# Five-phase attention block: self, cross, GEGLU, second cross-attention, feed-forward

A Trainium2 kernel in raw Bass, and a series of changes to it. Each change is traced through the code, then its result is given.

The kernel takes 32 × 64 rows through five phases, `SELF`, `CROSS`, `GEGLU`, `CROSS2` and `FFN`, each in eight groups of 256 rows. TensorE does the matmuls and transposes into eight PSUM banks: three rotating `stage` banks, four in `scp` and one in `out0p`. ScalarE and VectorE copy or add the results out, with Exp and Gelu on ScalarE, maxima, shifts and reciprocals on VectorE, and part of the normalising on GpSimd. The engines run their own streams, each working ahead on the next groups, and meet only through semaphores. `Counts` replays the program to give most waits their values, and for most uses `stage_for` makes TensorE wait until the use three places earlier in `cnt.uses` has been copied out of the bank.

## The inputs

The reference program's inputs, by name, type and shape:

~~~text
x: float32 [32, 64, 128]
ctx_768: float32 [32, 64, 96]
L0_xattn_Wq1: float32 [128, 1024]
L0_xattn_Wk1: float32 [128, 1024]
L0_xattn_Wv1: float32 [128, 1024]
L0_xattn_Wo1: float32 [1024, 128]
L0_xattn_bo1: float32 [128]
L0_xattn_Wq2: float32 [128, 1024]
L0_xattn_Wk2: float32 [96, 1024]
L0_xattn_Wv2: float32 [96, 1024]
L0_xattn_Wo2: float32 [1024, 128]
L0_xattn_bo2: float32 [128]
L0_xattn_Wp: float32 [128, 1024]
L0_xattn_bp: float32 [1024]
L0_xattn_Wf: float32 [512, 128]
L0_xattn_bf: float32 [128]
L0_xattn_g1: float32 [128]
L0_xattn_b1: float32 [128]
L0_xattn_g2: float32 [128]
L0_xattn_b2: float32 [128]
L0_xattn_g3: float32 [128]
L0_xattn_b3: float32 [128]
L1_xattn_Wq: float32 [128, 128]
L1_xattn_bq: float32 [128]
L1_xattn_Wk: float32 [96, 128]
L1_xattn_bk: float32 [128]
L1_xattn_Wv: float32 [96, 128]
L1_xattn_bv: float32 [128]
L1_xattn_Wo: float32 [128, 128]
L1_xattn_bo: float32 [128]
L1_xattn_ln_g: float32 [128]
L1_xattn_ln_b: float32 [128]
L1_xattn_W1: float32 [128, 512]
L1_xattn_b1: float32 [512]
L1_xattn_W2: float32 [512, 128]
L1_xattn_b2: float32 [128]
~~~

## The kernel

This version passes the check below. Parts that the changes do not touch are left out, as marked.

~~~python
import concourse.bass as bass
from concourse import mybir
from contextlib import ExitStack
F32 = mybir.dt.float32
F32R = mybir.dt.float32r
ACT = mybir.ActivationFunctionType
ALU = mybir.AluOpType
AX = mybir.AxisListType
B, N, D, C = 32, 64, 128, 96
H, DH = 16, 64
H1 = D // H
FF = 4 * D
EPS = 1e-5
ROWS = 128
TILES = B * N // ROWS
T = 2
GB = T * ROWS // N
GR = T * ROWS
GROUPS = TILES // T
PAIRS = H // 2
BANK = 512
SELF, CROSS, GEGLU, CROSS2, FFN = range(5)
PHASES = 5
WARM_UP = 12
WITH_CTX = (CROSS, CROSS2)
PROJ_BY_DVE = (5, 7)
def copiers(kind, i):
    if kind == "proj":
        return (0, 1) if i in PROJ_BY_DVE else (1, 0)
    if kind == "val":
        return 1, 1
    if kind == "av":
        return (1, 0) if i % 2 == 0 else (0, 1)
    if kind in ("x", "qk", "at", "up1", "pt"):
        return 1, 0
    return 0, 1
class Step:
# ... lines 38 to 45 left out
    def before(self):
        if self.first > 0:
            return Step(self.phase, self.first - 1, self.turn, self.turns)
        return Step(SELF, GROUPS - 1) if self.phase == CROSS else None
    def is_group(self, phase, first):
        return self.turn is None and self.phase == phase and self.first == first
    def at(self, scale, offset=0):
        if self.turn is None:
            return self.first * scale + offset
        return self.turn * (2 * scale) + (self.first * scale + offset)
class Counts:
# ... lines 57 to 65 left out
    def tick(self, name, key, n=1):
        self.total[name] = self.total.get(name, 0) + n
        self.value[(name, *key)] = self.total[name]
    def use(self, kind, p, g, i=0, staged=True):
        self.tick("full", (kind, p, g, i))
        for name, n in zip(("act", "dve"), copiers("up1" if kind == "up" and p == FFN else kind, i)):
            self.tick(name, (kind, p, g, i), n)
        if staged:
            self.uses.append((kind, p, g, i))
    def x(self, p, g):
        if p != CROSS2:
            for name in ("stats", "mean", "rstd", "biased"):
                self.tick(name, (p, g))
            if p in (SELF, CROSS) or (p == GEGLU and g < 2):
                self.tick("centred", (p, g))
            if p == FFN:
                self.tick("summed2", (p, g))
        self.tick("normed", (p, g))
        if p != CROSS2:
            self.tick("high", (p, g))
            self.tick("rest", (p, g))
        if p in WITH_CTX:
            self.tick(f"ctx{g % 2}", (p, g), 16)
            self.tick("ctx_turned", (p, g))
        self.use("x", p, g)
# ... lines 91 to 100 left out
    def qk(self, p, g):
        self.use("qk", p, g)
        self.tick("masked", (p, g))
    def group(self, p, g):
# ... lines 105 to 122 left out
            for i in (2, 3):
                self.use("av", p, g, i)
            self.tick("out0", (p, g))
            self.tick("added", (p, g))
        elif p == CROSS2:
            last = one.phase != CROSS2
            if g > 0:
                for i in (2, 3):
                    self.use("pt", p, g - 1, i)
            if not last:
                self.qk(p, g + 1)
                self.use("v", p, g + 1)
                if two.phase == CROSS2:
                    self.x(two.phase, two.first)
            self.tick("scores", (p, g))
            for t in range(T):
                self.softmax(p, g, t)
            for i in (0, 1):
                self.use("pt", p, g, i)
            if g > 0:
                self.use("at", p, g - 1)
                self.use("wo", p, g - 1)
            if not last and two.phase == FFN:
                self.x(two.phase, two.first)
            for name in ("out0", "norm", "atted"):
                self.tick(name, (p, g))
            if last:
                for i in (2, 3):
                    self.use("pt", p, g, i)
                self.p(one.phase, one.first, (0, 1))
                self.x(two.phase, two.first)
                self.use("at", p, g)
                self.p(one.phase, one.first, (2, 3))
                self.use("wo", p, g)
        else:
            if one:
# ... lines 159 to 183 left out
    def at(self, name, step, *rest, kind=None):
        head = (name,) if kind is None else (name, kind)
        tail = rest if kind is None else (rest or (0,))
        return self.linear(lambda g: self.value[(*head, step.phase, g, *tail)], step)
# ... lines 188 to 191 left out
def attention_blocks(nc, w, out):
    cnt = Counts()
    ctx = ExitStack()
    with ctx:
        def sb(name, shape, dt=F32):
            return ctx.enter_context(nc.sbuf_tensor(name, shape, dt))
        def ps(name, shape):
            return ctx.enter_context(nc.psum_tensor(name, shape, F32))
        def sem(name):
            return ctx.enter_context(nc.semaphore(name))
# ... lines 202 to 255 left out
        BIAS = 100
        FIRST_VECTORS = {G1: "L0_xattn_g1", B1_: "L0_xattn_b1", BIAS + BO1: "L0_xattn_bo1"}
        VECTORS = {G2: "L0_xattn_g2", B2_: "L0_xattn_b2", G3: "L0_xattn_g3", B3_: "L0_xattn_b3", G4: "L1_xattn_ln_g",
# ... lines 259 to 317 left out
        def each_group(eng, body, looks_far=False):
            for p in range(PHASES):
# ... lines 320 to 324 left out
                for g in range(lead):
                    body(Step(p, g))
                turns = (GROUPS - tail - lead) // 2
                with eng.Fori(0, turns) as turn:
                    body(Step(p, lead, turn, turns))
                    body(Step(p, lead + 1, turn, turns))
                for g in range(GROUPS - tail, GROUPS):
                    body(Step(p, g))
        def own_bank(kind, step):
            return kind == "down" or (kind == "up" and step.first >= 1) or \
                (kind == "x" and (step.first < 2 if step.phase == CROSS2 else step.first >= 2 and step.phase in (GEGLU, FFN)))
        def home(kind, step, i=0):
            if kind == "av" and i < 2:
                return scp[:, i, :]
            if not own_bank(kind, step):
                return stage[cnt.bank(kind, step, i)]
            if kind == "down":
                if step.is_group(GEGLU, GROUPS - 1):
                    return out0p
                return scp[:, 2 + step.parity, :]
            if kind == "x":
                return scp[:, 1, :]
            end = (cnt.start[("uses", step.phase, 0)] - 1) % 3
            return (stage[(end + 1) % 3], stage[(end + 2) % 3], out0p, stage[end])[i]
        def far(s):
            starts = s.turn is None and s.first == GROUPS - 1 and s.phase in (CROSS, CROSS2)
            three = s.ahead(3) if starts or s.phase in (GEGLU, FFN) else None
            return three if three and three.phase in (GEGLU, FFN) else None
        def masked_keys(s):
            return masked_k[:, s.parity, :, :].rearrange("p (b h) n -> p b h n", b=GB)
        def quarters(t):
# ... lines 356 to 378 left out
        def _(sp):
# ... lines 380 to 410 left out
            for p in WITH_CTX:
                for g in range(2):
                    if p == CROSS2:
                        sp.wait_ge(ctx_turned, cnt.at("ctx_turned", Step(CROSS, GROUPS - 2 + g)))
                    load_ctx(Step(p, g))
                with sp.Fori(0, GROUPS // 2 - 1) as turn:
                    for g in range(2):
                        sp.wait_ge(ctx_turned, cnt.at("ctx_turned", Step(p, g, turn, GROUPS // 2 - 1)))
                        load_ctx(Step(p, g + 2, turn, GROUPS // 2 - 1))
            o = out.rearrange("b n d -> (b n) d").rearrange("(t p) d -> p t d", p=ROWS)
            def store(step):
                sp.wait_ge(dve, cnt.at("dve", step, kind="down"))
                sp.dma_start(o[:, bass.ds(step.at(T), T), :],
                             row_slice(rows2, step, 0, T).rearrange("p (t d) -> p t d", d=D)).then_inc(stored, 16)
# ... lines 425 to 428 left out
            store(Step(FFN, GROUPS - 1))
            sp.wait_ge(stored, 16 * GROUPS)
        @block.tensor
        def _(pe):
            def stage_for(group, kind, step, i=0):
                n = cnt.uses.index((kind, step.phase, step.first, i))
                bank = home(kind, step, i)
                if own_bank(kind, step):
                    if kind == "up" and i == 3:
                        pe.wait_ge(dve, cnt.start_of("dve", group))
                    return bank
                if kind == "up" and i == 2 and step.is_group(GEGLU, 1):
                    pe.wait_ge(added, cnt.at("added", Step(CROSS, GROUPS - 1)))
                if group is not None and (group.phase in (GEGLU, FFN) or group.is_group(CROSS2, 0)):
                    into = n - cnt.start[("uses", group.phase, group.first)]
                    if into == 2 and cnt.uses[n - 3][0] != "down":
                        pe.wait_ge(dve, cnt.start_of("dve", group))
                    if into < 3:
                        return bank
                elif group is None and n < 3:
                    return bank
                kind, p, g, i = cnt.uses[n - 3]
                turn, turns = (group.turn, group.turns) if group is not None else (None, 1)
                a, v = copiers("up1" if kind == "up" and p == FFN else kind, i)
                if a:
                    pe.wait_ge(act, cnt.at("act", Step(p, g, turn, turns), i, kind=kind))
                if v:
                    pe.wait_ge(dve, cnt.at("dve", Step(p, g, turn, turns), i, kind=kind))
                return bank
            def keep_warm(bank, n):
                for _ in range(n):
                    nc.tensor.matmul(bank[:, 0:128], ident[:, :], ident[:, :], start=True, stop=True)
            def three(dst, weights, moving, start=True):
                (wh, wr), (mh, mr) = weights, moving
                nc.tensor.matmul(dst, wh, mh, start=start, stop=False)
                nc.tensor.matmul(dst, wh, mr, start=False, stop=False)
                return nc.tensor.matmul(dst, wr, mh, start=False, stop=True)
            def x_step(s, group):
                bank = stage_for(group, "x", s)
                pe.wait_ge(normed, cnt.at("normed", s))
                if s.phase in WITH_CTX:
                    pe.wait_ge(ctx_loaded[s.parity], cnt.at(f"ctx{s.parity}", s))
                    for t in range(T):
                        last = nc.tensor.transpose(bank[0:C, GR + t * ROWS:GR + (t + 1) * ROWS],
                                                   ctx_in[s.parity][:, t, :], ident[:, :])
                    last.then_inc(ctx_turned, 1)
                for t in range(T):
                    last = nc.tensor.transpose(bank[:, t * ROWS:(t + 1) * ROWS], xn[:, t, :], ident[:, :])
                last.then_inc(full, 1)
            def proj_step(s, group, which=range(8)):
                if which[0] == 0:
                    pe.wait_ge(rest, cnt.at("rest", s))
                for i in which:
                    if s.is_group(SELF, 0) and i % 2 == 0:
                        pe.wait_ge(rest_self, 1 + i // 2)
                    if s.is_group(CROSS, 0) and i % 4 == 0:
                        pe.wait_ge(rest_cross, 1 + i // 4)
                    weights, moving, k = ((wq_s, src[s.parity], D), (wk_s, keys_of(s), kdim[s.phase]))[i // 4]
                    bank = stage_for(group, "proj", s, i)
                    for e in range(2):
                        a = 2 * (i % 4) + e
                        last = three(bank[:, e * GR:(e + 1) * GR],
                                     [m[0:k, a * 128:(a + 1) * 128] for m in weights[s.phase]],
                                     [m[0:k, :] for m in moving])
                    last.then_inc(full, 1)
            def p_step(s, group, which=range(4)):
                par = s.parity
                if s.phase == CROSS2:
                    qk_step(s, group)
                    v_step(s, group)
                    return
                if which[0] == 0:
                    pe.wait_ge(rest, cnt.at("rest", s))
                if s.turn is None and s.first == 0 and which[0] == 0:
                    pe.wait_ge(rest_w, 1 if s.phase == GEGLU else 2)
                for i in which:
                    bank = stage_for(group, "up", s, i)
                    if s.phase == GEGLU:
                        three(bank[:, 0:GR], [m[:, i * 128:(i + 1) * 128] for m in wp_s], [m[:, :] for m in src[par]])
                        last = three(bank[:, GR:2 * GR], [m[:, FF + i * 128:FF + (i + 1) * 128] for m in wp_s],
                                     [m[:, :] for m in src[par]])
                    else:
                        last = three(bank[:, 0:GR], [m[:, i * 128:(i + 1) * 128] for m in w1_s],
                                     [m[:, :] for m in src[par]])
                    last.then_inc(full, 1)
# ... lines 514 to 529 left out
            def scores_step(s, t):
                if t == 0:
                    pe.wait_ge(act, cnt.at("act", s, 7, kind="proj"))
                    pe.wait_ge(dve, cnt.at("dve", s, PROJ_BY_DVE[-1], kind="proj"))
                    if s.before():
                        pe.wait_ge(act, cnt.at("act", s.before(), 0, kind="av"))
                        pe.wait_ge(dve, cnt.at("dve", s.before(), 1, kind="av"))
                for a in range(PAIRS):
                    for e in range(2):
                        h = slice(64 * e, 64 * e + 64)
                        for b in range(2):
                            n = slice((2 * t + b) * N, (2 * t + b + 1) * N)
                            last = nc.tensor.matmul(scp[64 * b:64 * b + 64, 2 * t + e, a * N:(a + 1) * N],
                                                    heads_of[0][h, a, n], heads_of[1][h, a, n], start=True, stop=True)
                last.then_inc(scores, 1)
            def cross2_scores_step(s, before):
                if before is None:
                    pe.wait_ge(act, cnt.at("act", Step(CROSS2, 1), kind="x"))
                    pe.wait_ge(dve, cnt.at("dve", Step(GEGLU, GROUPS - 2), kind="down"))
                else:
                    pe.wait_ge(shifted, cnt.at("shifted", before, 1))
                pe.wait_ge(masked, cnt.at("masked", s))
                for t in range(T):
                    for b in range(2):
                        for r in range(4):
                            q = slice(32 * r, 32 * r + 32)
                            last = nc.tensor.matmul(scp[64 * b:64 * b + 64, r, t * 4 * N:(t + 1) * 4 * N],
                                                    qT[s.parity][q, (2 * t + b) * N:(2 * t + b + 1) * N],
                                                    masked_keys(s)[q, 2 * t + b, :, :], start=True, stop=True)
                last.then_inc(scores, 1)
            def val_step(s, which):
                k = kdim[s.phase]
                if s.is_group(SELF, 0):
                    pe.wait_ge(rest_self, 5)
                if s.is_group(CROSS, 0):
# ... lines 565 to 569 left out
                                 [m[0:k, :].rearrange("p (m i d) -> p m i d", i=2, d=2 * DH)[:, :, i, :]
                                  for m in wv_s[s.phase]])
                    last.then_inc(full, 1)
            def turn_step(s, t):
                pe.wait_ge(probs, cnt.at("probs", s, t))
                for c in range(2):
                    for q in range(4):
                        a = 4 * c + q
                        last = nc.tensor.transpose(scp[:, 2 * t + c, q * 128:(q + 1) * 128],
                                                   pr[t][:, a * 128:(a + 1) * 128], ident[:, :])
                    last.then_inc(turned, 1)
            def cross2_turn_step(s, t):
                for c in range(2):
                    bank = stage_for(s, "pt", s, 2 * t + c)
                    if c == 0 and (s.is_group(CROSS2, 0) or (s.is_group(CROSS2, GROUPS - 1) and t == 0)):
                        keep_warm(bank, 5)
                    if c == 0:
                        pe.wait_ge(exped, cnt.at("exp", s, t))
                    for q in range(4):
                        a = 4 * c + q
                        last = nc.tensor.transpose(bank[:, q * 128:(q + 1) * 128],
                                                   pr[t][:, a * 128:(a + 1) * 128], ident[:, :])
                    last.then_inc(full, 1)
            def av_step(s, t):
                if t == 0:
                    banks = [home("av", s, i) for i in range(2)]
                else:
                    banks = [stage_for(s, "av", s, 2 + i) for i in range(2)]
                pe.wait_ge(act, cnt.at("act", s, 2 * t + 1, kind="val"))
                pe.wait_ge(dve, cnt.at("dve", s, 2 * t + 1, kind="val"))
                pe.wait_ge(pt_act, cnt.at("pt_act", s, t, 0))
                pe.wait_ge(pt_dve, cnt.at("pt_dve", s, t))
# ... lines 602 to 612 left out
            def out_step(s, t):
                before = s.before()
                if t == 0 and before:
                    pe.wait_ge(added, cnt.at("added", before))
                if t == 0 and s.turn is None and s.first == 0:
                    pe.wait_ge(loaded_w[s.phase]["o"], 16)
                pe.wait_ge(act, cnt.at("act", s, 2 * t, kind="av"))
                pe.wait_ge(dve, cnt.at("dve", s, 2 * t + 1, kind="av"))
                for a in range(PAIRS):
                    last = nc.tensor.matmul(out0p[:, t * D:(t + 1) * D], ot[:, a // 2, a % 2, t, :],
                                            wo_w[s.phase][:, a, :], start=(a == 0), stop=(a == PAIRS - 1))
                if t == 1:
                    last.then_inc(out0, 1)
            def cross2_out_step(s, t):
                if t == 0:
                    pe.wait_ge(dve, cnt.at("dve", s, kind="v"))
                    if s.is_group(CROSS2, 0):
                        pe.wait_ge(dve, cnt.at("dve", Step(GEGLU, GROUPS - 1), kind="down"))
                v = 2 * (H1 + 1)
                for a in range(PAIRS):
                    if a % 4 == 0:
                        pe.wait_ge(act, cnt.at("act", s, 2 * t + a // 4, kind="pt"))
                    for b in range(2):
                        last = nc.tensor.matmul(out0p[64 * b:64 * b + 64, (t * PAIRS + a) * v:(t * PAIRS + a + 1) * v],
                                                pt[t][:, a, 64 * b:64 * b + 64],
                                                vb[s.parity][:, 2 * t + b, a, :], start=True, stop=True)
                if t == 1:
                    last.then_inc(out0, 1)
            def at_step(s, group):
                bank = stage_for(group, "at", s)
                pe.wait_ge(atted, cnt.at("atted", s))
                for t in range(T):
                    last = nc.tensor.transpose(bank[:, t * ROWS:(t + 1) * ROWS], att[:, t, :], ident[:, :])
                last.then_inc(full, 1)
            def wo_step(s, group):
                bank = stage_for(group, "wo", s)
                pe.wait_ge(act, cnt.at("act", s, kind="at"))
                for t in range(T):
                    last = nc.tensor.matmul(bank[:, t * D:(t + 1) * D], attT[:, t * ROWS:(t + 1) * ROWS],
                                            wo1[:, :], start=True, stop=True)
                last.then_inc(full, 1)
            def group(s):
                one, two = s.ahead(1), s.ahead(2)
                if s.phase in (GEGLU, FFN) or s.is_group(CROSS2, 0):
                    pe.wait_ge(act, cnt.start_of("act", s))
                    pe.wait_ge(dve, cnt.start_of("dve", s) - 1)
                if s.phase in (SELF, CROSS):
                    before, last = s.before(), one.phase == GEGLU
# ... lines 661 to 678 left out
                    if last:
                        p_step(one, s, (2, 3))
                    x_step(two, s)
                    av_step(s, 1)
                    if last:
                        out_step(s, 0)
                        out_step(s, 1)
                elif s.phase == CROSS2:
                    before, last = s.before(), one.phase != CROSS2
                    if before:
                        cross2_turn_step(before, 1)
                    if not last:
                        qk_step(one, s)
                    if before:
                        cross2_out_step(before, 1)
                    if not last:
                        v_step(one, s)
                        if two.phase == CROSS2:
                            x_step(two, s)
                    cross2_turn_step(s, 0)
                    if before:
                        at_step(before, s)
                    cross2_out_step(s, 0)
                    if before:
                        wo_step(before, s)
                    if not last:
                        cross2_scores_step(one, s)
                        if two.phase == FFN:
                            x_step(two, s)
                    else:
                        cross2_turn_step(s, 1)
                        p_step(one, s, (0, 1))
                        cross2_out_step(s, 1)
                        x_step(two, s)
                        at_step(s, s)
                        p_step(one, s, (2, 3))
                        wo_step(s, s)
                else:
                    if one:
                        p_step(one, s, (0, 1))
                    if two:
                        x_step(two, s)
                    if one and one.phase == s.phase:
                        p_step(one, s, (2, 3))
                    bank = home("down", s)
                    wd = wf if s.phase == GEGLU else w2
                    for t in range(T):
                        for i in range(FF // 128):
                            last = nc.tensor.matmul(bank[:, t * D:(t + 1) * D],
                                                    hid[s.parity][:, i, t * ROWS:(t + 1) * ROWS], wd[:, i, :],
                                                    start=(i == 0), stop=(i == FF // 128 - 1))
                    last.then_inc(full, 1)
                    if one and one.phase == CROSS2:
                        cross2_scores_step(one, None)
            pe.wait_ge(made_ident, 2)
            keep_warm(out0p, WARM_UP)
            x_step(Step(SELF, 0), None)
            keep_warm(out0p, WARM_UP)
            proj_step(Step(SELF, 0), None, range(4))
            x_step(Step(SELF, 1), None)
            proj_step(Step(SELF, 0), None, range(4, 8))
            each_group(pe, group)
        @block.scalar
        def _(sc):
            def copy(dst, s):
                return nc.scalar.activation(dst, s, ACT.Copy)
            def x_step(s):
                sc.wait_ge(full, cnt.at("full", s, kind="x"))
                bank = home("x", s)
                if s.phase == CROSS2:
                    last = copy(xT[s.parity][:, :], bank[:, 0:GR])
                else:
                    g = {SELF: G1, CROSS: G2, GEGLU: G3, FFN: G4}[s.phase]
                    if s.is_group(CROSS, 0):
                        sc.wait_ge(loaded_small, 16 * len(VECTORS))
                    last = nc.scalar.activation(xT[s.parity][:, :], bank[:, 0:GR], ACT.Identity,
                                                scale=cols[:, g:g + 1], bias=cols[:, g + 1:g + 2])
                if s.phase in WITH_CTX:
                    last = copy(cT[s.parity][:, :], bank[0:C, GR:2 * GR])
                last.then_inc(act, 1)
                if s.phase == CROSS2:
                    return
                sc.wait_ge(act, cnt.at("act", s, kind="x"))
                last = copy(src[s.parity][0][:, :], xT[s.parity][:, :])
                if s.phase == CROSS:
                    last = copy(ctx_src[s.parity][0][:, :], cT[s.parity][:, :])
                last.then_inc(high, 1)
            def p_step(s, which=range(4)):
                par = s.parity
                if s.phase in (SELF, CROSS):
                    for i in which:
                        if i in PROJ_BY_DVE:
                            continue
                        sc.wait_ge(full, cnt.at("full", s, i, kind="proj"))
                        copy(*proj_copy(s, i)).then_inc(act, 1)
                elif s.phase == CROSS2:
                    sc.wait_ge(full, cnt.at("full", s, kind="qk"))
                    bank = home("qk", s)
                    nc.scalar.activation(qT[par][:, :], bank[:, 0:GR], ACT.Identity, bias=cols[:, BQ:BQ + 1])
                    nc.scalar.activation(kT[par][:, :], bank[:, GR:2 * GR], ACT.Identity,
                                         bias=cols[:, BK:BK + 1]).then_inc(act, 1)
                else:
                    for i in which:
                        sc.wait_ge(full, cnt.at("full", s, i, kind="up"))
                        bank = home("up", s, i)
                        if s.phase == GEGLU:
                            if i >= 2:
                                sc.wait_ge(dve, cnt.at("dve", s, i - 2, kind="up"))
                            nc.scalar.activation(ge[i % 2][:, :], bank[:, GR:2 * GR], ACT.Gelu,
                                                 bias=cols[:, BP + 4 + i:BP + 5 + i]).then_inc(gelued, 1)
                        else:
                            nc.scalar.activation(hid[par][:, i, :], bank[:, 0:GR], ACT.Gelu,
                                                 bias=cols[:, BF1 + i:BF1 + i + 1]).then_inc(act, 1)
            def exp_step(s, t):
                sc.wait_ge(shifted, cnt.at("shifted", s, t))
                nc.scalar.activation(pr[t][:, :], pr[t][:, :], ACT.Exp, scale=scale[s.phase]).then_inc(exped, 1)
            def load_table(function):
                nc.scalar.activation(seen_act[:, :], ident[:, 0:1], function)
# ... lines 797 to 799 left out
            def cross2_pt_step(s, t):
                for c in range(2):
                    sc.wait_ge(full, cnt.at("full", s, 2 * t + c, kind="pt"))
                    copy(pt[t][:, 4 * c:4 * c + 4, :],
                         home("pt", s, 2 * t + c)[:, :].rearrange("p (q n) -> p q n", q=4)).then_inc(act, 1)
# ... lines 805 to 817 left out
            def at_step(s):
                sc.wait_ge(full, cnt.at("full", s, kind="at"))
                copy(attT[:, :], home("at", s)[:, 0:GR]).then_inc(act, 1)
            def group(s):
                one, two = s.ahead(1), s.ahead(2)
                if s.phase in (SELF, CROSS):
# ... lines 824 to 847 left out
                    if s.is_group(SELF, GROUPS - 2):
                        high_step(CROSS, "v", high_cross)
                    if s.is_group(CROSS, 0):
                        sc.wait_ge(loaded_ffn, 16 * 8)
                        copy(wp_s[0][:, :], wp[:, :]).then_inc(high_w, 1)
                    if s.is_group(CROSS, 1):
                        copy(w1_s[0][:, :], w1[:, :]).then_inc(high_w, 1)
                    av_step(s, 1)
                elif s.phase == CROSS2:
                    before, last = s.before(), one.phase != CROSS2
                    if before:
                        cross2_pt_step(before, 1)
                    if not last:
                        p_step(one)
                    exp_step(s, 0)
                    if two.phase == CROSS2:
                        x_step(two)
                    cross2_pt_step(s, 0)
                    if before:
                        at_step(before)
                    exp_step(s, 1)
                    if not last and two.phase == FFN:
                        x_step(two)
                    if last:
                        cross2_pt_step(s, 1)
                        load_table(ACT.Gelu)
                        p_step(one, (0, 1))
                        x_step(two)
                        at_step(s)
                        p_step(one, (2, 3))
                else:
                    if one:
                        p_step(one, (0, 1))
                    if two:
                        x_step(two)
                    if one and one.phase == s.phase:
                        p_step(one, (2, 3))
# ... lines 885 to 899 left out
        def _(ve):
# ... lines 901 to 905 left out
            def stats_step(s):
# ... lines 907 to 916 left out
                nc.vector.tensor_scalar(veps[s.parity][:, :], mv[s.parity][:, :, 1], EPS, None, ALU.add)\
                    .then_inc(epsed, 1)
            def norm_step(s, turned=None):
                if turned:
                    ve.wait_ge(full, cnt.at("full", turned, kind="x"))
                if s.phase == CROSS2:
                    nc.vector.tensor_copy(xn[:, :, :], row_slice(rows, s, 0, T).rearrange("p (t d) -> p t d", t=T))\
                        .then_inc(normed, 1)
                    return
                ve.wait_ge(rooted, cnt.at("rstd", s))
                buf = rows2 if s.phase == FFN else rows
                for t in range(T):
                    last = nc.vector.tensor_scalar(xn[:, t, :], row_slice(buf, s, t), mv[s.parity][:, t, 0:1],
                                                   rstd[s.parity][:, t:t + 1], ALU.subtract, ALU.mult)
                last.then_inc(normed, 1)
            def p_step(s, which=range(4)):
                par = s.parity
                if s.phase in (SELF, CROSS):
                    for i in which:
                        if i not in PROJ_BY_DVE:
                            continue
                        ve.wait_ge(full, cnt.at("full", s, i, kind="proj"))
                        nc.vector.tensor_copy(*proj_copy(s, i)).then_inc(dve, 1)
                elif s.phase == CROSS2 and which[0] == 0:
                    ve.wait_ge(full, cnt.at("full", s, kind="v"))
                    bank = home("v", s)
                    for e in range(2):
                        h = slice(64 * e, 64 * e + 64)
                        v = bank[h, 0:GB * N].rearrange("p (b a d) -> p b a d", b=GB, d=H1)
                        vv = bias[h, BV, :].rearrange("p (a e d) -> p a e d", e=2, d=H1)[:, None, :, e, :]
                        last = nc.vector.tensor_tensor(vb[par][h, :, :, e * (H1 + 1):e * (H1 + 1) + H1], v,
                                                       vv.to_broadcast([64, GB, PAIRS, H1]), ALU.add)
                    last.then_inc(dve, 1)
                elif s.phase == GEGLU:
                    for i in which:
                        ve.wait_ge(gelued, cnt.at("gelu", s, i))
                        bank = home("up", s, i)
                        nc.vector.scalar_tensor_tensor(hid[par][:, i, :], bank[:, 0:GR], cols[:, BP + i:BP + i + 1],
                                                       ge[i % 2][:, :], op0=ALU.add, op1=ALU.mult).then_inc(dve, 1)
            def max_step(s, t):
                ve.wait_ge(scores, cnt.at("scores", s, t))
# ... lines 958 to 964 left out
            def cross2_max_step(s, t):
                ve.wait_ge(scores, cnt.at("scores", s))
                nc.vector.tensor_reduce(mx[:, t, :].rearrange("p (r h) -> p r h", h=4), quarters(t), AX.X, ALU.max)\
                    .then_inc(maxed, 1)
            def cross2_shift_step(s, t, before):
                if t == 1 and before:
                    ve.wait_ge(full, cnt.at("full", before, 3, kind="pt"))
                ve.wait_ge(maxed, cnt.at("max", s, t))
                nc.vector.tensor_tensor(pr[t][:, :].rearrange("p (r h n) -> p r h n", r=4, n=N), quarters(t),
                                        mx[:, t, :].rearrange("p (r h) -> p r h", h=4)[:, :, :, None]
                                        .to_broadcast([ROWS, 4, 4, N]), ALU.subtract).then_inc(shifted, 1)
            def cross2_norm_step(s):
                ve.wait_ge(out0, cnt.at("out0", s))
                o = out0p[:, 0:T * H * (H1 + 1)].rearrange("p (x v) -> p x v", v=H1 + 1)
                r = rc[:, :, :].rearrange("p t h -> p (t h)")[:, :, None]
                nc.vector.reciprocal(r, o[:, :, H1:H1 + 1]).then_inc(normr, 1)
                ve.wait_ge(normr, cnt.at("norm", s))
                nc.vector.tensor_tensor(att[:, :, :].rearrange("p t (h v) -> p (t h) v", v=H1), o[:, :, 0:H1],
                                        r.to_broadcast([ROWS, T * H, H1]), ALU.mult).then_inc(atted, 1)
            def sum_step(s, t):
                ve.wait_ge(exped, cnt.at("exp", s, t))
                nc.vector.tensor_reduce(sm[:, t, :], halves(pr[t][:, :]), AX.X, ALU.add).then_inc(summed, 1)
                ve.wait_ge(summed, cnt.at("sums", s, t))
                nc.vector.reciprocal(rc[:, t, :], sm[:, t, :]).then_inc(recip, 1)
            def val_step(s, which):
                for u in which:
                    ve.wait_ge(full, cnt.at("full", s, u, kind="val"))
                    nc.vector.tensor_copy(*value_copy(s, u, 1)).then_inc(dve, 1)
            def av_step(s, t):
                ve.wait_ge(full, cnt.at("full", s, 2 * t + 1, kind="av"))
                nc.vector.tensor_copy(*av_copy(s, 2 * t + 1)).then_inc(dve, 1)
            def pt_step(s, t):
                ve.wait_ge(turned, cnt.at("turned", s, t, 1))
                nc.vector.tensor_copy(pt[t][:, 4:8, :],
                                      scp[:, 2 * t + 1, :].rearrange("p (q n) -> p q n", q=4)).then_inc(pt_dve, 1)
            def out_step(s):
                ve.wait_ge(out0, cnt.at("out0", s))
                r = row_slice(rows, s, 0, T)
                nc.vector.tensor_tensor(r, out0p[:, 0:T * D], r, ALU.add).then_inc(added, 1)
            def wo_step(s):
                ve.wait_ge(full, cnt.at("full", s, kind="wo"))
                bank = home("wo", s)
                nc.vector.tensor_tensor(row_slice(rows2, s, 0, T).rearrange("p (t d) -> p t d", t=T),
                                        bank[:, 0:GR].rearrange("p (t d) -> p t d", t=T),
                                        bias[:, None, BO3, :].to_broadcast([ROWS, T, D]), ALU.add).then_inc(dve, 1)
            def group(s):
                one, two = s.ahead(1), s.ahead(2)
                three = far(s)
                if s.phase in (SELF, CROSS):
# ... lines 1014 to 1032 left out
                        p_step(one, (2, 3))
                    stats_step(s.ahead(3))
                    av_step(s, 1)
                    if last:
                        out_step(s)
                        norm_step(three, two)
                elif s.phase == CROSS2:
                    before, last = s.before(), one.phase != CROSS2
                    if two.phase == FFN:
                        stats_step(two)
                    cross2_max_step(s, 0)
                    cross2_shift_step(s, 0, before)
                    cross2_max_step(s, 1)
                    if not last:
                        p_step(one)
                    if before:
                        cross2_norm_step(before)
                    cross2_shift_step(s, 1, before)
                    if two.phase == FFN:
                        norm_step(two, one)
                    if before:
                        wo_step(before)
                    if last:
                        stats_step(three)
                        cross2_norm_step(s)
                        wo_step(s)
                        norm_step(three, two)
                else:
                    if two and two.phase != s.phase:
                        norm_step(two)
                    if s.phase == GEGLU:
                        p_step(one, (0,))
                    if three:
# ... lines 1066 to 1068 left out
                    if three:
                        norm_step(three, two)
                    ve.wait_ge(full, cnt.at("full", s, kind="down"))
                    if s.phase == GEGLU:
                        ve.wait_ge(biased, cnt.at("biased", s))
# ... lines 1074 to 1076 left out
                    r = row_slice(rows if s.phase == GEGLU else rows2, s, 0, T)
                    nc.vector.tensor_tensor(r, bank[:, 0:GR], r, ALU.add).then_inc(dve, 1)
            ve.wait_ge(loaded_rows[0], 16)
            stats_step(Step(SELF, 0))
# ... lines 1081 to 1097 left out
        def _(gp):
            nc.gpsimd.memset(ident[:, :], 0.0).then_inc(made_ident, 1)
            gp.wait_ge(made_ident, 1)
            nc.gpsimd.affine_select(out=ident[:, :], in_=ident[:, :], compare_op=ALU.not_equal, fill=1.0, base=0,
# ... lines 1102 to 1124 left out
            def rest_step(s):
# ... lines 1126 to 1133 left out
                last.then_inc(rest, 1)
            def norm_step(s, turned):
                if turned:
                    gp.wait_ge(full, cnt.at("full", turned, kind="x"))
                gp.wait_ge(rooted, cnt.at("rstd", s))
                nc.gpsimd.tensor_tensor(xn[:, :, :], row_slice(rows, s, 0, T).rearrange("p (t d) -> p t d", t=T),
                                        mv[s.parity][:, :, 0:1].to_broadcast([ROWS, T, D]), ALU.subtract)                    .then_inc(centred, 1)
                gp.wait_ge(centred, cnt.at("centred", s))
                nc.gpsimd.tensor_tensor(xn[:, :, :], xn[:, :, :], rstd[s.parity][:, :, None].to_broadcast([ROWS, T, D]),
                                        ALU.mult).then_inc(normed, 1)
# ... lines 1144 to 1159 left out
            def rows_step(s, turned):
                if s.turn is None and s.first == 2:
                    gp.wait_ge(dve, cnt.at("dve", Step(GEGLU, GROUPS - 1), kind="down"))
                gp.wait_ge(full, cnt.at("full", turned, kind="x"))
                nc.gpsimd.tensor_copy(xn[:, :, :], row_slice(rows, s, 0, T).rearrange("p (t d) -> p t d", t=T))\
# ... lines 1165 to 1228 left out
_OUTS = [((B, N, D), "float32")]
def kernel(**inputs):
# ... lines 1231 to 1236 left out
    for name, value in inputs.items():
        a = _np.ascontiguousarray(value)
        arrays[f"in_{name}_dram"] = a
        aps[name] = nc.dram_tensor(f"in_{name}_dram", a.shape, _mybir.dt.from_np(a.dtype), kind="ExternalInput").ap()
    outs = [nc.dram_tensor(f"out_{i}_dram", shape, _mybir.dt.from_np(_np.dtype(dtype)), kind="ExternalOutput").ap()
# ... lines 1242 to 1246 left out
~~~

## The check

Each version is built for the chip and then run in the instruction-level simulator with its race detector on. The run must end, and the outputs must be finite and agree with the reference within bounds. A version can fail by a data race (a PSUM bank conflict among them), a semaphore race, a deadlock, NaN or inf, wrong values, a read of memory that it has not written, or a refusal by the build. The simulator fills memory that was never written with NaN and refuses most reads of bytes that still belong to an earlier tile.

## Change 1, to the kernel above

This one passes the check and is taken as given; a later change starts from it.

~~~diff
--- before.py
+++ after.py
@@ -731,9 +731,9 @@
                     if one and one.phase == CROSS2:
                         cross2_scores_step(one, None)
             pe.wait_ge(made_ident, 2)
-            keep_warm(out0p, WARM_UP)
+            for _ in range(WARM_UP):
+                nc.tensor.matmul(out0p[:, 0:128], ident[:, :], ident[:, :], start=True, stop=True)
             x_step(Step(SELF, 0), None)
-            keep_warm(out0p, WARM_UP)
             proj_step(Step(SELF, 0), None, range(4))
             x_step(Step(SELF, 1), None)
             proj_step(Step(SELF, 0), None, range(4, 8))
~~~

## Change 2, on top of change 1

~~~diff
--- before.py
+++ after.py
@@ -21,7 +21,7 @@
 BANK = 512
 SELF, CROSS, GEGLU, CROSS2, FFN = range(5)
 PHASES = 5
-WARM_UP = 12
+WARM_UP = 8
 WITH_CTX = (CROSS, CROSS2)
 PROJ_BY_DVE = (5, 7)
 def copiers(kind, i):
@@ -132,8 +132,7 @@
             if not last:
                 self.qk(p, g + 1)
                 self.use("v", p, g + 1)
-                if two.phase == CROSS2:
-                    self.x(two.phase, two.first)
+                self.x(two.phase, two.first)
             self.tick("scores", (p, g))
             for t in range(T):
                 self.softmax(p, g, t)
@@ -142,8 +141,6 @@
             if g > 0:
                 self.use("at", p, g - 1)
                 self.use("wo", p, g - 1)
-            if not last and two.phase == FFN:
-                self.x(two.phase, two.first)
             for name in ("out0", "norm", "atted"):
                 self.tick(name, (p, g))
             if last:
@@ -339,8 +336,6 @@
             if not own_bank(kind, step):
                 return stage[cnt.bank(kind, step, i)]
             if kind == "down":
-                if step.is_group(GEGLU, GROUPS - 1):
-                    return out0p
                 return scp[:, 2 + step.parity, :]
             if kind == "x":
                 return scp[:, 1, :]
@@ -455,9 +450,6 @@
                 if v:
                     pe.wait_ge(dve, cnt.at("dve", Step(p, g, turn, turns), i, kind=kind))
                 return bank
-            def keep_warm(bank, n):
-                for _ in range(n):
-                    nc.tensor.matmul(bank[:, 0:128], ident[:, :], ident[:, :], start=True, stop=True)
             def three(dst, weights, moving, start=True):
                 (wh, wr), (mh, mr) = weights, moving
                 nc.tensor.matmul(dst, wh, mh, start=start, stop=False)
@@ -545,7 +537,7 @@
             def cross2_scores_step(s, before):
                 if before is None:
                     pe.wait_ge(act, cnt.at("act", Step(CROSS2, 1), kind="x"))
-                    pe.wait_ge(dve, cnt.at("dve", Step(GEGLU, GROUPS - 2), kind="down"))
+                    pe.wait_ge(dve, cnt.at("dve", Step(GEGLU, GROUPS - 1), kind="down"))
                 else:
                     pe.wait_ge(shifted, cnt.at("shifted", before, 1))
                 pe.wait_ge(masked, cnt.at("masked", s))
@@ -579,12 +571,9 @@
                                                    pr[t][:, a * 128:(a + 1) * 128], ident[:, :])
                     last.then_inc(turned, 1)
             def cross2_turn_step(s, t):
+                pe.wait_ge(exped, cnt.at("exp", s, t))
                 for c in range(2):
                     bank = stage_for(s, "pt", s, 2 * t + c)
-                    if c == 0 and (s.is_group(CROSS2, 0) or (s.is_group(CROSS2, GROUPS - 1) and t == 0)):
-                        keep_warm(bank, 5)
-                    if c == 0:
-                        pe.wait_ge(exped, cnt.at("exp", s, t))
                     for q in range(4):
                         a = 4 * c + q
                         last = nc.tensor.transpose(bank[:, q * 128:(q + 1) * 128],
@@ -626,8 +615,6 @@
             def cross2_out_step(s, t):
                 if t == 0:
                     pe.wait_ge(dve, cnt.at("dve", s, kind="v"))
-                    if s.is_group(CROSS2, 0):
-                        pe.wait_ge(dve, cnt.at("dve", Step(GEGLU, GROUPS - 1), kind="down"))
                 v = 2 * (H1 + 1)
                 for a in range(PAIRS):
                     if a % 4 == 0:
@@ -693,8 +680,7 @@
                         cross2_out_step(before, 1)
                     if not last:
                         v_step(one, s)
-                        if two.phase == CROSS2:
-                            x_step(two, s)
+                        x_step(two, s)
                     cross2_turn_step(s, 0)
                     if before:
                         at_step(before, s)
@@ -703,8 +689,6 @@
                         wo_step(before, s)
                     if not last:
                         cross2_scores_step(one, s)
-                        if two.phase == FFN:
-                            x_step(two, s)
                     else:
                         cross2_turn_step(s, 1)
                         p_step(one, s, (0, 1))
@@ -860,14 +844,12 @@
                     if not last:
                         p_step(one)
                     exp_step(s, 0)
-                    if two.phase == CROSS2:
+                    if not last:
                         x_step(two)
                     cross2_pt_step(s, 0)
                     if before:
                         at_step(before)
                     exp_step(s, 1)
-                    if not last and two.phase == FFN:
-                        x_step(two)
                     if last:
                         cross2_pt_step(s, 1)
                         load_table(ACT.Gelu)
~~~

The change moves the last GEGLU `down` from `out0p` to `scp`, runs the first FFN `x_step` earlier, and removes or shortens warm-ups. Two things are to be checked: whether `cross2_scores_step` overwrites that `scp` bank only after VectorE has added the `down`, and whether VectorE can raise the `normed` that `x_step` awaits without anything TensorE issues after it.

For GEGLU group 7 `home` now gives `scp[:, 3, :]`, last filled by the `down` of group 5. Before its own `down`, TensorE's group 7 runs `x_step(two, s)`, whose `normed` VectorE raises at the head of its group 7, behind the adds of groups 5 and 6 in a FIFO queue. `cross2_scores_step` then waits for `Step(GEGLU, GROUPS - 1)` before it writes the four banks. That add waits for the `full` already issued and for `biased`; VectorE first needs `scores` in `cross2_max_step`, after the add. The bank is free and no circle forms.

In CROSS2 group 6 `x_step(two, s)` waits for the `normed` of FFN 0. Ahead of it VectorE needs the `scores` of group 6, issued in group 5, `full` of `v` 7, `out0` of group 5 and `full` of `pt` (5, 3). `cross2_turn_step(before, 1)`, `cross2_out_step(before, 1)` and `v_step(one, s)` all precede `x_step`, and ScalarE copies that `pt` first in its body. `norm_step(two, one)` itself waits for the `x` of CROSS2 7, issued in group 5, and for `rooted`, fed by `stats_step(two)`. So `normed` arrives without later TensorE work.

Verdict: it passes the check.

Result: the version passed the check.

## Change 3, on top of change 2

~~~diff
--- before.py
+++ after.py
@@ -21,7 +21,7 @@
 BANK = 512
 SELF, CROSS, GEGLU, CROSS2, FFN = range(5)
 PHASES = 5
-WARM_UP = 8
+WARM_UP = 12
 WITH_CTX = (CROSS, CROSS2)
 PROJ_BY_DVE = (5, 7)
 def copiers(kind, i):
@@ -450,6 +450,9 @@
                 if v:
                     pe.wait_ge(dve, cnt.at("dve", Step(p, g, turn, turns), i, kind=kind))
                 return bank
+            def keep_warm(n):
+                for _ in range(n):
+                    nc.tensor.matmul(out0p[:, BANK - 128:BANK], ident[:, :], ident[:, :], start=True, stop=True)
             def three(dst, weights, moving, start=True):
                 (wh, wr), (mh, mr) = weights, moving
                 nc.tensor.matmul(dst, wh, mh, start=start, stop=False)
@@ -688,8 +691,11 @@
                     if before:
                         wo_step(before, s)
                     if not last:
+                        if two.phase == FFN:
+                            keep_warm(4)
                         cross2_scores_step(one, s)
                     else:
+                        keep_warm(4)
                         cross2_turn_step(s, 1)
                         p_step(one, s, (0, 1))
                         cross2_out_step(s, 1)
@@ -715,9 +721,9 @@
                     if one and one.phase == CROSS2:
                         cross2_scores_step(one, None)
             pe.wait_ge(made_ident, 2)
-            for _ in range(WARM_UP):
-                nc.tensor.matmul(out0p[:, 0:128], ident[:, :], ident[:, :], start=True, stop=True)
+            keep_warm(WARM_UP)
             x_step(Step(SELF, 0), None)
+            keep_warm(WARM_UP)
             proj_step(Step(SELF, 0), None, range(4))
             x_step(Step(SELF, 1), None)
             proj_step(Step(SELF, 0), None, range(4, 8))
@@ -1024,14 +1030,14 @@
                         stats_step(two)
                     cross2_max_step(s, 0)
                     cross2_shift_step(s, 0, before)
+                    if two.phase == FFN:
+                        norm_step(two, one)
                     cross2_max_step(s, 1)
                     if not last:
                         p_step(one)
                     if before:
                         cross2_norm_step(before)
                     cross2_shift_step(s, 1, before)
-                    if two.phase == FFN:
-                        norm_step(two, one)
                     if before:
                         wo_step(before)
                     if last:
~~~

The change adds dummy matmuls on the last 128 columns of `out0p` at start-up and late in CROSS2, and moves VectorE's FFN `norm_step` before `cross2_max_step(s, 1)`. Two things are to be checked: whether no VectorE read of `out0p` can overlap a `keep_warm` write to its bank, and whether the earlier `norm_step` waits only on increments that can arrive by then.

`cross2_norm_step` makes the VectorE reads of `out0p` in CROSS2, and its second instruction raises `atted`. TensorE waits for `atted` in `at_step(before, s)`, which in group 6 and in group 7 stands ahead of the new `keep_warm(4)`. So the reads of groups 5 and 6 are over before the dummies start. The following read waits for an `out0` raised by `cross2_out_step(..., 1)`, issued after the dummies, and matmuls complete in program order. The start-up dummies precede every reader.

Between the two halves of a group's output the dummies write columns 384 to 511, while `cross2_out_step` fills 0 to 287. A starting matmul clears written-bits and not data (the Trainium skill, "PSUM — Partial Sum Buffer"), and each output slice is one complete matmul, so the first half survives.

In group 6 the moved `norm_step(two, one)` waits for the `x` of CROSS2 7, which TensorE issued in group 5, and in group 7 for the `x` of FFN 0, issued in group 6. `rooted` is fed by `stats_step(two)` at the head of each body. Neither wait needs `cross2_max_step(s, 1)`.

Verdict: it passes the check.

Result: the version passed the check.

## Change 4, on top of change 2

~~~diff
--- before.py
+++ after.py
@@ -21,7 +21,7 @@
 BANK = 512
 SELF, CROSS, GEGLU, CROSS2, FFN = range(5)
 PHASES = 5
-WARM_UP = 8
+WARM_UP = 12
 WITH_CTX = (CROSS, CROSS2)
 PROJ_BY_DVE = (5, 7)
 def copiers(kind, i):
@@ -450,6 +450,9 @@
                 if v:
                     pe.wait_ge(dve, cnt.at("dve", Step(p, g, turn, turns), i, kind=kind))
                 return bank
+            def keep_warm(n):
+                for _ in range(n):
+                    nc.tensor.matmul(out0p[:, BANK - 128:BANK], ident[:, :], ident[:, :], start=True, stop=True)
             def three(dst, weights, moving, start=True):
                 (wh, wr), (mh, mr) = weights, moving
                 nc.tensor.matmul(dst, wh, mh, start=start, stop=False)
@@ -680,7 +683,11 @@
                         cross2_out_step(before, 1)
                     if not last:
                         v_step(one, s)
+                        if two.phase == FFN:
+                            keep_warm(8)
                         x_step(two, s)
+                    if last:
+                        keep_warm(4)
                     cross2_turn_step(s, 0)
                     if before:
                         at_step(before, s)
@@ -688,8 +695,11 @@
                     if before:
                         wo_step(before, s)
                     if not last:
+                        if two.phase == FFN:
+                            keep_warm(4)
                         cross2_scores_step(one, s)
                     else:
+                        keep_warm(4)
                         cross2_turn_step(s, 1)
                         p_step(one, s, (0, 1))
                         cross2_out_step(s, 1)
@@ -715,9 +725,9 @@
                     if one and one.phase == CROSS2:
                         cross2_scores_step(one, None)
             pe.wait_ge(made_ident, 2)
-            for _ in range(WARM_UP):
-                nc.tensor.matmul(out0p[:, 0:128], ident[:, :], ident[:, :], start=True, stop=True)
+            keep_warm(WARM_UP)
             x_step(Step(SELF, 0), None)
+            keep_warm(WARM_UP)
             proj_step(Step(SELF, 0), None, range(4))
             x_step(Step(SELF, 1), None)
             proj_step(Step(SELF, 0), None, range(4, 8))
@@ -1024,14 +1034,14 @@
                         stats_step(two)
                     cross2_max_step(s, 0)
                     cross2_shift_step(s, 0, before)
+                    if two.phase == FFN:
+                        norm_step(two, one)
                     cross2_max_step(s, 1)
                     if not last:
                         p_step(one)
                     if before:
                         cross2_norm_step(before)
                     cross2_shift_step(s, 1, before)
-                    if two.phase == FFN:
-                        norm_step(two, one)
                     if before:
                         wo_step(before)
                     if last:
~~~

The change adds dummy matmuls on the last 128 columns of `out0p` at start-up and at four places late in CROSS2, and moves VectorE's FFN `norm_step` earlier. Two things are to be checked: whether `keep_warm` ahead of `at_step` is ordered against `cross2_norm_step(before)` reading the `out0p` bank, and whether the earlier `norm_step` waits only on increments that can arrive by then.

TensorE's group 6 body issues `cross2_out_step(before, 1)`, which raises `out0` for group 5, then `v_step(one, s)`, then `keep_warm(8)`: eight matmuls on `out0p[:, BANK - 128:BANK]` with no wait of their own. VectorE, once it has the `v` of group 7, enters `cross2_norm_step(before)`. Its `out0` wait is met at 8 + 8 + 6 = 22, and `nc.vector.reciprocal` reads `out0p`. The sign that those reads are over is `atted`, and TensorE waits for it only in `at_step(before, s)`, further down. Nothing orders the eight writes against the reciprocal.

The reads lie in columns 0 to 287 and the writes in 384 to 511, on all 128 partitions. Two engines on one bank and quadrant collide even at disjoint columns, and the chip raises an error (the Trainium skill, "PSUM — Partial Sum Buffer").

The `keep_warm(4)` under `if last:` has the same gap in group 7, but group 6 comes first. The moved `norm_step` is harmless: in group 6 it needs the `x` of CROSS2 7, issued in group 5, and `rooted`, fed by `stats_step(two)`. The kernel has a data race on `out0p`.

Verdict: it fails with a data race.

Result: the version failed with a data race.

~~~text
PsumBankConflict: PSUM bank conflict (core 0): DVE READ(out0p) and the earlier PE WRITE(out0p) both use PSUM bank 7, partitions 0-31, and nothing orders them: the earlier instruction is PE instruction #4404 and engine DVE is only synchronized with PE instructions through #4396. Two engines may not access one 2048-byte PSUM bank within the same 32-partition quadrant at the same time, reads included and whether or not their bytes overlap (here partitions 0-127 on PE and 0-127 on DVE): the bank is one single-ported RAM per partition and the hardware does not arbitrate. On trn2 the NEFF runs to completion and NRT reports TRAINIUM_NC_ERROR_TYPE_PSUM_COLLISION (NRT_EXEC_COMPLETED_WITH_ERR, code 1004), a colliding read can return corrupted data and a colliding Activation or DVE write is mostly dropped; measured for every pairing of a PE write, an Activation read or write and a DVE read or write in one block, clean across quadrants and across banks. Order the two with a semaphore wait, or put them on different banks. (neuron-cc's scheduler fences such pairs, in a pass concourse does not run; Tile serializes the accesses to each PSUM bank.)
[cut]
~~~

## Change 5, to the kernel above

~~~diff
--- before.py
+++ after.py
@@ -545,7 +545,7 @@
             def cross2_scores_step(s, before):
                 if before is None:
                     pe.wait_ge(act, cnt.at("act", Step(CROSS2, 1), kind="x"))
-                    pe.wait_ge(dve, cnt.at("dve", Step(GEGLU, GROUPS - 2), kind="down"))
+                    pe.wait_ge(dve, cnt.at("dve", Step(GEGLU, GROUPS - 1), kind="down"))
                 else:
                     pe.wait_ge(shifted, cnt.at("shifted", before, 1))
                 pe.wait_ge(masked, cnt.at("masked", s))
~~~

The change makes the first `cross2_scores_step` wait on `dve` for the `down` of GEGLU group `GROUPS - 1` instead of `GROUPS - 2`. Two things are to be checked: whether VectorE can reach that count without the scores TensorE issues after the wait, and whether the new count still implies that the `down` of group `GROUPS - 2` has been read out of `scp`.

At the end of GEGLU group 7 TensorE issues the `down` matmuls into `out0p`, raises `full` with the last of them, and only then calls `cross2_scores_step(one, None)`. On VectorE the group 7 body runs `norm_step(two)`, which copies rows, and `p_step(one, (0,))`, which needs the `full` of `v` for CROSS2 0; TensorE issued that in `p_step(one, (0, 1))` of the same group. `far` gives nothing here, since three groups ahead lies in CROSS2. The add then waits for the `full` of `down` and for `biased`, and raises `dve`. VectorE first needs `scores` in `cross2_max_step`, in its next body. So the awaited count is reached while TensorE stands at the wait.

The `down` of group 6 lies in `scp[:, 2, :]` and that of group 5 in `scp[:, 3, :]`. Every printed `then_inc(dve, 1)` is on a VectorE instruction, and VectorE's queue is strict FIFO. The group 7 add follows both earlier adds, so its count is higher and includes them. `scp[:, 1, :]` keeps its own guard, the `act` wait for the `x` of CROSS2 1. The change takes no guard away from any of the four banks.

Verdict: it passes the check.

Result: the version passed the check.

## Change 6, on top of change 2

~~~diff
--- before.py
+++ after.py
@@ -21,7 +21,7 @@
 BANK = 512
 SELF, CROSS, GEGLU, CROSS2, FFN = range(5)
 PHASES = 5
-WARM_UP = 8
+WARM_UP = 12
 WITH_CTX = (CROSS, CROSS2)
 PROJ_BY_DVE = (5, 7)
 def copiers(kind, i):
@@ -450,6 +450,9 @@
                 if v:
                     pe.wait_ge(dve, cnt.at("dve", Step(p, g, turn, turns), i, kind=kind))
                 return bank
+            def keep_warm(bank, n):
+                for _ in range(n):
+                    nc.tensor.matmul(bank[:, 0:128], ident[:, :], ident[:, :], start=True, stop=True)
             def three(dst, weights, moving, start=True):
                 (wh, wr), (mh, mr) = weights, moving
                 nc.tensor.matmul(dst, wh, mh, start=start, stop=False)
@@ -457,6 +460,8 @@
                 return nc.tensor.matmul(dst, wr, mh, start=False, stop=True)
             def x_step(s, group):
                 bank = stage_for(group, "x", s)
+                if group is not None and group.phase == CROSS2 and s.phase == FFN:
+                    keep_warm(bank, 8)
                 pe.wait_ge(normed, cnt.at("normed", s))
                 if s.phase in WITH_CTX:
                     pe.wait_ge(ctx_loaded[s.parity], cnt.at(f"ctx{s.parity}", s))
@@ -571,9 +576,12 @@
                                                    pr[t][:, a * 128:(a + 1) * 128], ident[:, :])
                     last.then_inc(turned, 1)
             def cross2_turn_step(s, t):
-                pe.wait_ge(exped, cnt.at("exp", s, t))
                 for c in range(2):
                     bank = stage_for(s, "pt", s, 2 * t + c)
+                    if c == 0 and s.is_group(CROSS2, GROUPS - 1):
+                        keep_warm(bank, 6)
+                    if c == 0:
+                        pe.wait_ge(exped, cnt.at("exp", s, t))
                     for q in range(4):
                         a = 4 * c + q
                         last = nc.tensor.transpose(bank[:, q * 128:(q + 1) * 128],
@@ -715,9 +723,9 @@
                     if one and one.phase == CROSS2:
                         cross2_scores_step(one, None)
             pe.wait_ge(made_ident, 2)
-            for _ in range(WARM_UP):
-                nc.tensor.matmul(out0p[:, 0:128], ident[:, :], ident[:, :], start=True, stop=True)
+            keep_warm(out0p, WARM_UP)
             x_step(Step(SELF, 0), None)
+            keep_warm(out0p, WARM_UP)
             proj_step(Step(SELF, 0), None, range(4))
             x_step(Step(SELF, 1), None)
             proj_step(Step(SELF, 0), None, range(4, 8))
~~~

The change adds dummy matmuls on the bank from `stage_for` in the FFN `x_step` and the last group's `cross2_turn_step`, moves the `exped` wait after them, and restores start-up warm-ups. Two things are to be checked: whether `stage_for` returns each such bank only after its previous contents were copied out, and whether every transpose into `bank` still follows its `normed` or `exped` wait.

`stage_for` waits on the copier of `cnt.uses[n - 3]` before it returns a staged bank. In group 6 the uses run `pt` (5, 2), `pt` (5, 3), `qk` 7, `v` 7, `x` of FFN 0, so the eight dummies follow ScalarE's copy of `pt` (5, 3). In group 7 the `x` of FFN 1 comes after `pt` (7, 3) and two `up` uses, so its wait is for `pt` (7, 3). `pt` (7, 0) follows `wo` 5, `pt` (6, 2), `pt` (6, 3) and waits on `dve` for `wo` 5; `pt` (7, 2) follows `pt` (7, 1), `at` 6, `wo` 6 and waits on `act`. Each bank is drained. The start-up dummies on `out0p` precede all its readers.

In `x_step` the `normed` wait stands below `keep_warm` and above every transpose. In `cross2_turn_step` the `c == 0` pass reaches the `exped` wait before its `q` loop, and the `c == 1` pass comes later in the same stream, so all eight transposes follow it. The dummies read only `ident`. The transposes then rewrite columns 0 to 127 before `full` rises, so ScalarE copies none of the dummy values.

Verdict: it passes the check.

Result: the version passed the check.
